# A change to a kernel

A Trainium2 kernel in raw Bass. Each change is traced through the code before it is run; then its result is given, and at the end why.

## The inputs

The reference program's inputs, by name, type and shape:

~~~text
x: float32 [8, 128, 512]
itok_B_2_6: int32 [8]
itok_Bx16_0_63: int32 [8, 16]
itok_B_207_1644: int32 [8]
condB_codebook: float32 [8]
itok_B_3_7: int32 [8]
L0_cond_W_gate: float32 [1376, 512]
L0_cond_W_up: float32 [1376, 512]
L0_cond_W_down: float32 [512, 1376]
L0_cond_A_gate: float32 [1, 16, 16, 512]
L0_cond_B_gate: float32 [1, 16, 1376, 16]
L0_cond_A_up: float32 [1, 16, 16, 512]
L0_cond_B_up: float32 [1, 16, 1376, 16]
L0_cond_A_down: float32 [1, 16, 16, 1376]
L0_cond_B_down: float32 [1, 16, 512, 16]
L1_cond_Wq: float32 [4096, 512]
L1_cond_Wk: float32 [1024, 512]
L1_cond_Wv: float32 [1024, 512]
L1_cond_Wo: float32 [512, 4096]
L1_cond_q_norm_w: float32 [128]
L1_cond_k_norm_w: float32 [128]
L1_cond_k_cache: float32 [64, 32, 8, 128]
L1_cond_v_cache: float32 [64, 32, 8, 128]
L2_cond_weight: float32 [512, 512]
L2_cond_scale_log: float32 [512, 4, 1]
L2_cond_lora_A: float32 [64, 512]
L2_cond_lora_B: float32 [512, 64]
L3_cond_weight: float32 [8, 512, 512]
~~~

## The kernel

This version passes the check below. Parts that the changes do not touch are left out, as marked.

~~~python
from contextlib import ExitStack
import numpy as np
import concourse.bass as bass
from concourse import mybir
F32 = mybir.dt.float32
F32R = mybir.dt.float32r
BF16 = mybir.dt.bfloat16
I32 = mybir.dt.int32
ALU = mybir.AluOpType
ACT = mybir.ActivationFunctionType
AX_X = mybir.AxisListType.X
P = 128
B, T, HID = 8, 128, 512
# ... lines 14 to 19 left out
HT = HALF * T
FP = FC * P
CH = FC + 1
D, HQ, HK = 128, 32, 8
REP = HQ // HK
# ... lines 25 to 27 left out
KEYS = L + T
KC = KEYS // P
SPLIT = KEYS // 2
QW = REP * D
QKV = QW + 2 * D
# ... lines 33 to 41 left out
SCALE = 1.0 / float(np.sqrt(D))
# ... lines 43 to 50 left out
LOWEST = -3.0e38
class Unit:
# ... lines 53 to 56 left out
    def exists(self):
        return self.turn is not None or 0 <= self.k < UNITS
    def back(self, n):
        return self.turn is not None or self.k >= n
# ... lines 61 to 68 left out
    def count(self, per, n):
        return self.k * per + n if self.turn is None else self.turn * (B * per) + (self.k * per + n)
# ... lines 71 to 83 left out
def p_slot(u, h):
    return 2 * (u.k % 2) + h if h < 2 else 2 + h
def rows(m):
    return P if m < FC - 1 else FTAIL
def cond_resid_kernel(nc, ins, out):
    ctx = ExitStack()
    with ctx:
        def dram(name, shape):
            return nc.dram_tensor(name, shape, F32, kind="Internal").ap()
        def sem(name):
            return ctx.enter_context(nc.semaphore(name))
        def keep(name, shape, dt=F32):
            return ctx.enter_context(nc.sbuf_tensor(name, shape, dt))
        k_pages = dram("k_pages", (B, L, HK, D))
# ... lines 98 to 103 stand in the diff
        ring1 = ctx.enter_context(nc.psum_tensor("ring1", [P, 512], F32))
        o_ps = ctx.enter_context(nc.psum_tensor("o_ps", [P, 512], F32))
        proj_ps = ctx.enter_context(nc.psum_tensor("proj_ps", [P, 512], F32))
        score_ps = [sc0, sc1]
        ring = [ring0, ring1]
        gate_ps, up_ps = o_ps[:, :], proj_ps[:, :]
        lad_ps = ring0[:, :]
        seq_ps = [sc0[:, 0, :], sc0[:, 1, :], sc1[:, 0, :], sc1[:, 1, :]]
        turn_ps = [ring1[:, :], o_ps[:, :], ring1[:, :], o_ps[:, :]] + seq_ps
        down_ps = [o_ps[:, :], proj_ps[:, :]]
        x_sb = keep("x_sb", [P, B, HID])
        rope_tab = keep("rope_tab", [P, 4, B, D])
# ... lines 116 to 120 left out
        def l0_sb(name, shape, dt=F32):
            return l0.enter_context(nc.sbuf_tensor(name, shape, dt))
# ... lines 123 to 148 left out
        nw = l0_sb("nw", [P, 3, D])
# ... lines 150 to 154 left out
        def l1_sb(name, shape, dt=F32):
            return l1.enter_context(nc.sbuf_tensor(name, shape, dt))
        stage = l1_sb("stage", [P, 2, QKV])
        wh = l1_sb("wh", [P, C, QKV], F32R)
        wl = l1_sb("wl", [P, C, QKV], F32R)
        woh = l1_sb("woh", [P, REP, HID], F32R)
        wol = l1_sb("wol", [P, REP, HID], F32R)
        k_raw = l1_sb("k_raw", [P, L])
        v_raw = l1_sb("v_raw", [P, LC, D])
        xh = l1_sb("xh", [P, B, C, T], F32R)
        xl = l1_sb("xl", [P, B, C, T], F32R)
        vh = l1_sb("vh", [P, 2, LC, D], F32R)
        vl = l1_sb("vl", [P, 2, LC, D], F32R)
        vnh = l1_sb("vnh", [P, 4, D], F32R)
        vnl = l1_sb("vnl", [P, 4, D], F32R)
# ... lines 170 to 176 stand in the diff
        k_sin = l1_sb("k_sin", [P, D])
        qTh = l1_sb("qTh", [P, 2, QW], F32R)
        qTl = l1_sb("qTl", [P, 2, QW], F32R)
        kTh = l1_sb("kTh", [P, 2, KEYS], F32R)
        kTl = l1_sb("kTl", [P, 2, KEYS], F32R)
        p_sb = l1_sb("p_sb", [P, 6, KEYS])
        pTh = l1_sb("pTh", [P, KC, QW], F32R)
        pTl = l1_sb("pTl", [P, KC, QW], F32R)
        oTh = l1_sb("oTh", [P, QW], F32R)
        oTl = l1_sb("oTl", [P, QW], F32R)
        var = l1_sb("var", [P, 2, 8])
# ... lines 188 to 195 stand in the diff
        def l2_sb(name, shape, dt=F32):
            return l2.enter_context(nc.sbuf_tensor(name, shape, dt))
        w2_raw = l2_sb("w2_raw", [P, C, HID])
        w3_raw = l2_sb("w3_raw", [P, 2, C, HID])
        x2T_h = l2_sb("x2T_h", [P, 2, C * T], F32R)
        x2T_l = l2_sb("x2T_l", [P, 2, C * T], F32R)
        x3T_h = l2_sb("x3T_h", [P, 2, C * T], F32R)
        x3T_l = l2_sb("x3T_l", [P, 2, C * T], F32R)
        w3_h = l2_sb("w3_h", [P, 2, C, HID], F32R)
        w2_h = l2_sb("w2_h", [P, C, HID], F32R)
        w2_l = l2_sb("w2_l", [P, C, HID], F32R)
        w3_l = l2_sb("w3_l", [P, 2, C, HID], F32R)
        l2.close()
        names = """idx_in xT_in lad_in lb_in lbd_in zero_set w_zero wd_zero xh_set xl_set w_hi w_lo wd_hi wd_lo wd_used lad_hi lad_lo t_masked t_hi t_lo act_f act_hi act_lo key_copied l2_in code_in nw_in len_in
        ident_set iota_set blk_set const_set w2_put w2_in w2_ready delta delta_copied sl_in scale_exp scale_inv scale_put w2_loaded
        t_done gate_up silu lad_used down x1_added
# ... lines 212 to 219 stand in the diff
        wd_in = [sem(f"wd_in_{n}") for n in range(3)]
        x_in = [sem(f"x_in_{n}") for n in range(2)]
        k_page_in = [sem(f"k_page_in_{b}") for b in range(B)]
        v_page_in = [sem(f"v_page_in_{b}") for b in range(B)]
        stage_in = [sem(f"stage_in_{n}") for n in range(2)]
        k_load = sem("k_load")
        v_load = sem("v_load")
        w3_load = [sem(f"w3_load_{n}") for n in range(2)]
        block = ctx.enter_context(nc.Block())
        def w_count(q):
            whole, n = divmod(q, CH)
            if q % 2 == 0:
# ... lines 232 to 243 left out
        def _(sp):
# ... lines 245 to 286 left out
            def load_group(g):
# ... lines 288 to 300 left out
                load(prep[:, 1, :], scale_dram[0, g, :].partition_broadcast(P), S["w2_in"])
                load(prep[:, 2, :], scale_dram[1, g, :].partition_broadcast(P), S["w2_in"])
# ... lines 303 to 342 left out
            def of_head(pages, u):
                v = pages[u.seq, :, :, :].rearrange("(c p) h d -> p c (h d)", p=P)
                return v[:, :, bass.ds(u.head * D, D)]
            def load_k(u):
# ... lines 347 to 351 left out
                for j in range(D // PSIZE):
                    sp.dma_start(k_raw[j * PSIZE:(j + 1) * PSIZE, :].rearrange("r (i c) -> r i c", c=PSIZE),
                                 pages[:, :, bass.ds(u.head * D + j * PSIZE, PSIZE)]).then_inc(k_load, 16)
            def load_v(u):
                if u.turn is None and u.k < B or u.turn is not None:
                    sp.wait_ge(v_page_in[u.seq], NPP * 16)
                if u.turn is not None or u.k >= 1:
                    sp.wait_ge(S["vl_set"], u.count(1, 0))
# ... lines 360 to 391 left out
                        load_wo(first, h)
            def load_out(u, h):
                if u.new_head():
                    if h < 2:
                        sp.wait_ge(S["wqkv_l"], u.heads(C, h + 3))
                    else:
                        sp.wait_ge(S["wo_l"], u.heads(REP, h - 1))
                    load_wo(u, h)
            def load_in(u, c):
                if u.new_head():
                    if c < 2:
                        sp.wait_ge(S["wo_l"], (u + -1).heads(REP, c + 3))
# ... lines 404 to 409 stand in the diff
                if u.exists() and (u.turn is not None or u.k > 0):
                    load_k(u)
                load_in(u + 4, 0)
                load_out(u + -1, 1)
                if (u + -1).exists() and (u.turn is not None or u.k > 1):
                    load_v(u + -1)
                load_in(u + 1, 2)
# ... lines 417 to 422 stand in the diff
            sp.wait_ge(S["kv_done"], UNITS)
            load(w2_raw[:, :, :], w2_dram, S["w2_loaded"])
            for b in range(B):
                if b >= 2:
                    sp.wait_ge(S["w3_lo"], b - 1)
                a = sp.value_load(idx[0:1, B * NPP + B + b:B * NPP + B + b + 1], min_val=0, max_val=7)
                load(w3_raw[:, b % 2, :, :], ins["W3T"][bass.ds(a, 1), :, :, :].rearrange("a p c n -> (a p) c n"), w3_load[b % 2])
            for b in range(B):
                sp.wait_ge(S["x4_added"], b + 1)
                load(out[b, :, :], x_sb[:, b, :], S["stored"])
            sp.wait_ge(S["stored"], 16 * B)
        @block.gpsimd
        def _(pool):
            pool.dma_start(scales[:, 0, :], ins["slT"].rearrange("g (a n) -> (g a) n", n=C * HID // P)).then_inc(S["sl_in"], 16)
            pool.dma_start(len_i[:, :], ins["lens"].partition_broadcast(P)).then_inc(S["len_in"], 16)
            pool.dma_start(nw[:, 2, 0:D // 2], ins["inv_freq"].partition_broadcast(P)).then_inc(S["nw_in"], 16)
            pool.dma_start(nw[:, 0, :], ins["qw"].partition_broadcast(P)).then_inc(S["nw_in"], 16)
            pool.dma_start(nw[:, 1, :], ins["kw"].partition_broadcast(P)).then_inc(S["nw_in"], 16)
# ... lines 441 to 449 left out
            pool.affine_select(out=v, in_=v, compare_op=ALU.is_ge, fill=0.0, base=0,
                               pattern=[[-RANK, B], [0, T]], channel_multiplier=1).then_inc(S["blk_set"], 1)
            pool.wait_ge(S["blk_set"], 2)
            pool.affine_select(out=v, in_=v, compare_op=ALU.is_ge, fill=0.0, base=RANK - 1,
                               pattern=[[RANK, B], [0, T]], channel_multiplier=-1).then_inc(S["blk_set"], 1)
# ... lines 455 to 459 left out
            pool.dma_start(small[:, 0:NCODE], ins["code"].partition_broadcast(P)).then_inc(S["code_in"], 16)
# ... lines 461 to 477 left out
            pool.wait_ge(S["idx_in"], 48)
            for n in range(2, 2 + 2 * EARLY):
                pool.wait_ge(S["gate_up"], 2 * n + 1)
                copy_values(8 * (n - 2), 8 * (n - 1))
            def split_v(u):
                if not u.exists():
                    return
                pool.wait_ge(S["vh_set"], u.count(1, 1))
                pool.tensor_tensor(vl[:, u.k % 2, :, :], v_raw[:, :, :], vh[:, u.k % 2, :, :].bitcast(F32), ALU.subtract
                                   ).then_inc(S["vl_set"], 1)
            def turn_and_norm(u):
                if not u.exists():
# ... lines 490 to 495 stand in the diff
                    pool.tensor_tensor(
                        dst[:, :, s, :], src[:, :, 1 - s, :],
                        rope_tab[:, 1, b, s * 64:(s + 1) * 64].unsqueeze(1).to_broadcast([P, REP, 64]),
                        ALU.mult).then_inc(S["qsin"], 1)
                pool.wait_ge(S["qsin"], u.count(2, 2))
                pool.wait_ge(S["qcos"], u.count(1, 1))
                pool.tensor_tensor(q_cos[:, :], q_cos[:, :], q_sin[:, :], ALU.add).then_inc(S["qrope"], 1)
                pool.wait_ge(S["k_copied"], u.count(1, 1))
                if u.back(1):
                    pool.wait_ge(S["ksum"], u.count(1, 0))
                for s in range(2):
                    pool.tensor_tensor(k_sin[:, s * 64:(s + 1) * 64], k_sb[:, (1 - s) * 64:(2 - s) * 64],
                                       rope_tab[:, 3, b, s * 64:(s + 1) * 64], ALU.mult).then_inc(S["ksin"], 1)
                pool.wait_ge(S["k_var"], u.count(1, 1))
                if u.back(2):
                    pool.wait_ge(S["krope"], u.count(1, -1))
                pool.tensor_tensor(rstd[:, u.k % 2, REP:REP + 1], var[:, u.k % 2, REP:REP + 1], half_neg[:, 0:1],
                                   ALU.pow).then_inc(S["k_pow"], 1)
                pool.wait_ge(S["kch"], u.count(1, 1))
                pool.tensor_tensor(kTl[:, u.k % 2, 0:L], k_turned[:, :], kTh[:, u.k % 2, 0:L].bitcast(F32), ALU.subtract
                                   ).then_inc(S["kcl"], 1)
                pool.wait_ge(S["q_var"], u.count(1, 1))
                if u.back(2):
                    pool.wait_ge(S["exped"], (u + -2).count(REP, REP))
                    pool.wait_ge(S["biased"], (u + -2).count(REP, REP))
                pool.tensor_tensor(rstd[:, u.k % 2, 0:REP], var[:, u.k % 2, 0:REP], half_neg[:, 0:REP],
# ... lines 522 to 530 left out
        def _(act_e):
# ... lines 532 to 535 left out
            def copy_delta(g):
# ... lines 537 to 539 left out
                act_e.activation(prep[:, 3, :], ring[1][:, :], ACT.Copy, scale=0.5).then_inc(S["delta_copied"], 1)
            def high_x(hf, c):
# ... lines 542 to 544 left out
                act_e.activation(xT_h[:, c, :], xT_raw[:, c, :], ACT.Copy).then_inc(S["xh_set"], 1)
            def split_w(q):
                hf, n = divmod(q, CH)
                act_e.wait_ge(w_in[q % 2], w_count(q))
                if n == 0:
                    if hf:
                        act_e.wait_ge(S["gate_up"], 2 * (hf * FC - 1))
                    for k in range(2):
                        i = act_e.activation(w_h[:, q % 2, k, 0:C, :].rearrange("p c (b r) -> p b c r", b=B),
                                             lora_factors(q % 2)[:, k, :, :, :], ACT.Copy)
# ... lines 555 to 566 left out
                act_e.activation(w_h[:, q % 2, :, 0:C, :], w_blocks(q % 2), ACT.Copy)
                act_e.activation(w_h[:, q % 2, :, C, :], lb[:, :, m * P:(m + 1) * P], ACT.Copy).then_inc(S["w_hi"], 1)
            def high_t(hf, k):
                act_e.wait_ge(S["t_masked"], 3 * hf + k + 1)
                act_e.activation(tb_h[:, k, :], tb_raw, ACT.Copy).then_inc(S["t_hi"], 1)
            def high_act(n):
                act_e.wait_ge(S["act_f"], n + 1)
                act_e.activation(act_h[:, n % FC, :], e_sb[:, n % 2, :], ACT.Copy).then_inc(S["act_hi"], 1)
# ... lines 575 to 578 left out
                act_e.activation(lad_h[:, n % 2, :].rearrange("p (b r) -> p b r", b=B), lad[:, :, n % FC, :], ACT.Copy
                                 ).then_inc(S["lad_hi"], 1)
            def split_wd(q):
# ... lines 582 to 591 left out
                act_e.activation(wd_h[:, q % 2, :], wd_source(q), ACT.Copy).then_inc(S["wd_hi"], 1)
            def split_wqkv(u, c):
                if c == 0 and u.back(1):
                    act_e.wait_ge(S["kv_done"], u.count(1, 0))
                act_e.wait_ge(stage_in[c % 2], staged(u, "in", c))
                act_e.activation(wh[:, c, :], stage[:, c % 2, :], ACT.Copy).then_inc(S["wqkv_h"], 1)
            def split_wo(u, h):
                if h == 0 and u.back(1):
                    act_e.wait_ge(S["y"], u.count(1, 0))
                act_e.wait_ge(stage_in[h % 2], staged(u, "out", h))
                act_e.activation(woh[:, h, :], stage[:, h % 2, 0:HID], ACT.Copy).then_inc(S["wo_h"], 1)
# ... lines 603 to 609 left out
            def high_x1(b):
                act_e.wait_ge(S["x1T"], b + 1)
                act_e.activation(xh[:, b, :, :], turn_ps[b].rearrange("p (c t) -> p c t", c=C),
                                 ACT.Copy).then_inc(S["x1h"], 1)
# ... lines 614 to 671 left out
                if k in (7, 9):
                    split_wo(first, k - 7)
                    split_wo(first, k - 6)
                if k in (5, 7, 9, 11):
                    high_x1(k // 2 - 2)
            def new_wqkv(u, c):
                if u.new_head():
                    split_wqkv(u, c)
            def new_wo(u, h):
                if u.new_head():
                    split_wo(u, h)
            def exp(u, h):
# ... lines 684 to 700 stand in the diff
                act_e.wait_ge(S["pt"], u.count(KC, c + 1))
                if u.back(1):
                    act_e.wait_ge(S["pv"], u.count(KC, c + 1 - KC))
                act_e.activation(pTh[:, c, :], ring[c % 2][:, :], ACT.Copy).then_inc(S["pth"], 1)
            def high_v(u):
                if not u.exists():
                    return
                act_e.wait_ge(v_load, u.count(16, 16))
                if u.back(2):
                    act_e.wait_ge(S["pv"], (u + -2).count(KC, KC))
                act_e.activation(vh[:, u.k % 2, :, :], v_raw[:, :, :], ACT.Copy).then_inc(S["vh_set"], 1)
# ... lines 712 to 721 stand in the diff
                act_e.wait_ge(S["q_done"], u.count(1, 1))
                if u.back(1):
                    act_e.wait_ge(S["qcos"], u.count(1, 0))
                    act_e.wait_ge(S["qsin"], u.count(2, 0))
                act_e.activation(q_sb[:, :], proj_ps[:, :], ACT.Copy).then_inc(S["q_copied"], 1)
            def square_q(u):
# ... lines 728 to 735 stand in the diff
                    return
                act_e.wait_ge(S["kv_done"], u.count(1, 1))
                if u.back(1):
                    act_e.wait_ge(S["kcos"], u.count(1, 0))
                    act_e.wait_ge(S["ksin"], u.count(2, 0))
                act_e.activation(k_sb[:, :], proj_ps[:, 0:D], ACT.Copy).then_inc(S["k_copied"], 1)
            def high_new_v(u):
                if not u.exists():
                    return
                act_e.wait_ge(S["kv_done"], u.count(1, 1))
                if u.back(4):
                    act_e.wait_ge(S["pv"], (u + -4).count(KC, KC))
                act_e.activation(vnh[:, u.k % 4, :], proj_ps[:, D:2 * D], ACT.Copy).then_inc(S["vnh_set"], 1)
            def square_k(u):
                if not u.exists():
# ... lines 751 to 757 stand in the diff
                    act_e.wait_ge(S["score"], (u + -2).count(REP, REP))
            def high_cached_k(u):
                if not u.exists():
                    return
                slot_free(u)
                act_e.wait_ge(S["kcT"], u.count(1, 1))
                act_e.activation(kTh[:, u.k % 2, 0:L], k_turned[:, :], ACT.Copy).then_inc(S["kch"], 1)
            def high_q(u):
                if not u.exists():
                    return
                slot_free(u)
                act_e.wait_ge(S["qT"], u.count(1, 1))
                act_e.activation(qTh[:, u.k % 2, :], ring[0][:, :], ACT.Copy).then_inc(S["qh"], 1)
            def high_new_k(u):
                if not u.exists():
                    return
                slot_free(u)
                act_e.wait_ge(S["knT"], u.count(1, 1))
                act_e.activation(kTh[:, u.k % 2, L:KEYS], ring[1][:, 0:T], ACT.Copy).then_inc(S["knh"], 1)
            def step(u):
                high_v(u + -2)
                high_o(u + -3)
                exp(u + -2, 1)
                high_q(u + -1)
                new_wqkv(u, 2)
                high_new_k(u + -1)
                exp(u + -2, 2)
# ... lines 785 to 792 stand in the diff
                    for b in range(HALF, B):
                        high_x1(b)
                high_pt(u + -2, 0)
                high_pt(u + -2, 1)
                exp(u + -1, 0)
                copy_k(u)
                high_pt(u + -2, 2)
                high_new_v(u)
                new_wqkv(u + 1, 0)
                square_k(u)
                high_pt(u + -2, 3)
                new_wo(u + -2, 2)
# ... lines 805 to 810 left out
            def high_w3(b):
# ... lines 812 to 816 left out
                act_e.activation(w3_h[:, b % 2, :, :], w3_raw[:, b % 2, :, :], ACT.Copy).then_inc(S["w3_hi"], 1)
            def high_x2(b):
# ... lines 819 to 821 left out
                act_e.activation(x2T_h[:, b % 2, :], ring[0][:, :], ACT.Copy).then_inc(S["x2T_hi"], 1)
            def high_x3(b):
# ... lines 824 to 826 left out
                act_e.activation(x3T_h[:, b % 2, :], ring[1][:, :], ACT.Copy).then_inc(S["x3T_hi"], 1)
            act_e.wait_ge(S["kv_done"], UNITS)
            act_e.wait_ge(S["w2_loaded"], 16)
            act_e.activation(w2_h[:, :, :], w2_raw[:, :, :], ACT.Copy).then_inc(S["w2_hi"], 1)
# ... lines 831 to 839 left out
        def _(pe):
# ... lines 841 to 909 left out
            def down(hf, k):
# ... lines 911 to 917 left out
                for j in range(HALF):
                    if k == 0 and hf:
                        pe.wait_ge(S["x1_added"], j + 1)
                    ts = slice(j * T, (j + 1) * T)
# ... lines 922 to 982 left out
            def project_q(u):
                if not u.exists():
                    return
                if u.back(3):
                    pe.wait_ge(S["y_added"], (u + -3).count(1, 1))
                elif u.k >= 1:
                    pe.wait_ge(S["k_copied"], u.count(1, 0))
                    pe.wait_ge(S["vnl_set"], u.count(1, 0))
                else:
                    pe.wait_ge(S["act_f"], 2 * FC)
                project(u, 0, QW, "q_done")
# ... lines 994 to 996 left out
            def project_kv(u):
# ... lines 998 to 1000 left out
                project(u, QW, 2 * D, "kv_done")
            def scores(u, h):
                if not u.exists():
                    return
                hs = slice(h * D, (h + 1) * D)
                par = u.k % 2
                if h == 0:
                    for name in ("qh", "ql", "kch", "kcl", "knh", "knl"):
                        pe.wait_ge(S[name], u.count(1, 1))
                if h >= 2 or u.back(1):
                    pe.wait_ge(S["topped"], u.count(REP, h - 1))
                else:
                    pe.wait_ge(S["x1l"], B)
                for s in range(2):
                    ks = slice(s * SPLIT, (s + 1) * SPLIT)
                    for k, (a, w) in enumerate(((qTh, kTh), (qTh, kTl), (qTl, kTh))):
                        i = mm(score_ps[h % 2][:, s, 0:SPLIT], a[:, par, hs], w[:, par, ks], start=k == 0, stop=k == 2)
                i.then_inc(S["score"], 1)
            def transpose_p(u, c):
# ... lines 1020 to 1027 stand in the diff
                    if (u + 1).exists():
                        pe.wait_ge(S["knl"], (u + 1).count(1, 1))
                else:
                    pe.wait_ge(S["ptl"], u.count(KC, c - 1))
                for h in range(REP):
                    i = nc.tensor.transpose(ring[c % 2][:, h * P:(h + 1) * P], p_sb[:, p_slot(u, h), c * P:(c + 1) * P], ident[:, :])
                i.then_inc(S["pt"], 1)
            def attend(u, c):
                if not u.exists():
                    return
                pe.wait_ge(S["ptl"], u.count(KC, c + 1))
                if c == 0:
# ... lines 1040 to 1046 stand in the diff
                    high, low = vnh[:, u.k % 4, :], vnl[:, u.k % 4, :]
                for k, (a, w) in enumerate(((high, pTh), (high, pTl), (low, pTh))):
                    i = mm(o_ps[:, :], a, w[:, c, :], start=c == 0 and k == 0, stop=c == KC - 1 and k == 2)
                i.then_inc(S["pv"], 1)
            def output(u):
                if not u.exists():
                    return
                pe.wait_ge(S["oh"], u.count(1, 1))
                pe.wait_ge(S["ol"], u.count(1, 1))
                if (u + 2).exists():
                    pe.wait_ge(S["k_copied"], (u + 2).count(1, 1))
                    pe.wait_ge(S["vnl_set"], (u + 2).count(1, 1))
                else:
                    pe.wait_ge(S["y_added"], u.count(1, 0))
                k = 0
                for h in range(REP):
                    if u.seq == 0:
                        pe.wait_ge(S["wo_h"], u.heads(REP, h + 1))
                        pe.wait_ge(S["wo_l"], u.heads(REP, h + 1))
                    hs = slice(h * D, (h + 1) * D)
                    for a, w in ((oTh, woh), (oTh, wol), (oTl, woh)):
                        i = mm(proj_ps[:, :], a[:, hs], w[:, h, :], start=k == 0, stop=k == 3 * REP - 1)
                        k += 1
                i.then_inc(S["y"], 1)
            def transpose_queries(u):
                if not u.exists():
                    return
                pe.wait_ge(S["qrope"], u.count(1, 1))
                if u.back(2):
                    pe.wait_ge(S["ptl"], (u + -2).count(KC, 5))
                elif u.k == 1:
                    pe.wait_ge(S["ql"], 1)
                for h in range(REP):
                    i = nc.tensor.transpose(ring[0][:, h * P:(h + 1) * P], q_cos[:, h * P:(h + 1) * P], ident[:, :])
                i.then_inc(S["qT"], 1)
            def transpose_new(u):
# ... lines 1083 to 1085 left out
                if u.back(2):
                    pe.wait_ge(S["ptl"], (u + -2).count(KC, 4))
# ... lines 1088 to 1113 left out
            def layer3(b):
# ... lines 1115 to 1118 left out
                three(down_ps[1], [((x3T_h[:, b % 2, c * T:(c + 1) * T], x3T_l[:, b % 2, c * T:(c + 1) * T]),
                                    (w3_h[:, b % 2, c, :], w3_l[:, b % 2, c, :])) for c in range(C)], True, True
                      ).then_inc(S["l3_done"], 1)
            def layer2(b):
# ... lines 1123 to 1127 left out
                three(down_ps[0], [((x2T_h[:, b % 2, c * T:(c + 1) * T], x2T_l[:, b % 2, c * T:(c + 1) * T]),
# ... lines 1129 to 1134 left out
            pe.wait_ge(S["ptl"], UNITS * KC)
            pe.wait_ge(S["y_added"], UNITS - B + 1)
            turn_x(0, 0, "x2T_done")
            pe.wait_ge(S["y_added"], UNITS)
# ... lines 1139 to 1148 left out
        def _(dve):
# ... lines 1150 to 1164 left out
            for b in range(B):
                i = v.tensor_scalar(ang[:, b * 64:(b + 1) * 64], nw[:, 2, 0:64], pos[:, b:b + 1], None, ALU.mult)
            then(i)
            def reduce_angles(n):
                quarter = 0.25 * n
                red = prep[:, 2 + n, :]
                then(v.tensor_scalar(turns, ang, 1.0 / TWO_PI, quarter, ALU.mult, ALU.add))
                then(v.tensor_scalar(turns, turns, ROUND, None, ALU.add))
                then(v.tensor_scalar(turns, turns, ROUND, None, ALU.subtract))
                then(v.scalar_tensor_tensor(red, turns, -PI_A, ang, ALU.mult, ALU.add))
                then(v.scalar_tensor_tensor(red, turns, -PI_B, red, ALU.mult, ALU.add))
                then(v.scalar_tensor_tensor(red, turns, -PI_C, red, ALU.mult, ALU.add))
                then(v.tensor_scalar(red, red, quarter * TWO_PI, PI_IN, ALU.add, ALU.min))
                v.tensor_scalar(red, red, -PI_IN, None, ALU.max).then_inc(S["ang_ready"], 1)
            def low_x(hf, c):
                dve.wait_ge(S["xh_set"], C * hf + c + 1)
                v.tensor_tensor(xT_l[:, c, :], xT_raw[:, c, :], xT_h[:, c, :].bitcast(F32), ALU.subtract
                                ).then_inc(S["xl_set"], 1)
            def split_w(q):
                hf, n = divmod(q, CH)
                dve.wait_ge(S["w_hi"], q + 1)
                if n == 0:
                    for k in range(2):
                        i = v.tensor_tensor(w_l[:, q % 2, k, 0:C, :].rearrange("p c (b r) -> p b c r", b=B),
                                            lora_factors(q % 2)[:, k, :, :, :],
                                            w_h[:, q % 2, k, 0:C, :].rearrange("p c (b r) -> p b c r", b=B).bitcast(F32),
                                            ALU.subtract)
# ... lines 1192 to 1194 left out
                v.tensor_tensor(w_l[:, q % 2, :, C, :], lb[:, :, m * P:(m + 1) * P], w_h[:, q % 2, :, C, :].bitcast(F32),
                                ALU.subtract)
                v.tensor_tensor(w_l[:, q % 2, :, 0:C, :], w_blocks(q % 2), w_h[:, q % 2, :, 0:C, :].bitcast(F32),
                                ALU.subtract).then_inc(S["w_lo"], 1)
# ... lines 1199 to 1201 left out
            def mask_t(hf, k):
# ... lines 1203 to 1209 left out
                v.tensor_tensor(tb_raw, src, blk[:, hf * HT:(hf + 1) * HT], ALU.mult).then_inc(S["t_masked"], 1)
            def low_t(hf, k):
                dve.wait_ge(S["t_hi"], 3 * hf + k + 1)
                v.tensor_tensor(tb_l[:, k, :], tb_raw, tb_h[:, k, :].bitcast(F32), ALU.subtract).then_inc(S["t_lo"], 1)
            def split_wd(q):
                dve.wait_ge(S["wd_hi"], q + 1)
                v.tensor_tensor(wd_l[:, q % 2, :], wd_source(q), wd_h[:, q % 2, :].bitcast(F32), ALU.subtract
# ... lines 1217 to 1221 left out
            v.reciprocal(scales[:, 1, :], scales[:, 0, :]).then_inc(S["scale_inv"], 1)
# ... lines 1223 to 1235 left out
            def masks():
                dve.wait_ge(S["key_copied"], 1)
                then(v.tensor_scalar(nw[:, 0, :], nw[:, 0, :], SCALE, None, ALU.mult))
                v.memset(mask[:, :, L:KEYS], 0.0)
                for b in range(B):
                    i = v.tensor_scalar(mask[:, b, 0:L], key, lens[:, b:b + 1], NEG, ALU.is_ge, ALU.mult)
                i.then_inc(S["mask_ready"], 1)
            def rotary_tables():
# ... lines 1244 to 1248 left out
                for n in range(2):
                    v.tensor_tensor(rope_tab[:, 2 * n, :, 0:64], cos, wide(n, 0), ALU.mult)
                    v.tensor_tensor(rope_tab[:, 2 * n, :, 64:128], cos, wide(n, 1), ALU.mult).then_inc(S["rope_ready"], 1)
                    v.tensor_tensor(rope_tab[:, 2 * n + 1, :, 64:128], sin, wide(n, 0), ALU.mult)
                    v.scalar_tensor_tensor(rope_tab[:, 2 * n + 1, :, 0:64], sin, -1.0, wide(n, 1),
                                           ALU.mult, ALU.mult).then_inc(S["rope_ready"], 1)
            code, cmax, thr = small[:, 0:NCODE], small[:, 33:34], small[:, 8:8 + NCODE - 1]
            def codebook():
# ... lines 1257 to 1259 left out
                then(v.reciprocal(cmax, cmax))
                then(v.tensor_scalar(code, code, cmax, None, ALU.mult))
                then(v.tensor_tensor(thr, small[:, 0:NCODE - 1], small[:, 1:NCODE], ALU.add))
                then(v.tensor_scalar(thr, thr, 0.5, None, ALU.mult))
            def weight2(g, part):
                w, scale, norm, delta = (prep[:, n, :] for n in range(4))
                tmp = w
                leaf = [prep[:, 4 + n, :] for n in range(4)]
                if part == 0:
# ... lines 1269 to 1271 left out
                    then(v.tensor_tensor(norm, w, norm, ALU.mult))
                elif part == 1 or part == 2:
                    if g:
                        dve.wait_ge(S["w2_put"], 16 * g)
                    for n in (2 * part - 2, 2 * part - 1):
                        t = thr[:, 2 * n:2 * n + 1]
                        v.tensor_scalar(leaf[n], norm, t, code[:, 2 * n + 1:2 * n + 2], ALU.is_gt, ALU.mult)
                        then(v.tensor_scalar(tmp, norm, t, code[:, 2 * n:2 * n + 1], ALU.is_le, ALU.mult))
# ... lines 1280 to 1284 left out
                elif part == 4:
                    then(v.tensor_tensor(tmp, leaf[0], norm, ALU.subtract))
                    then(v.tensor_tensor(tmp, tmp, norm, ALU.add))
                    then(v.tensor_tensor(tmp, tmp, scale, ALU.mult))
                    v.tensor_tensor(leaf[0], tmp, delta, ALU.add).then_inc(S["w2_ready"], 1)
            def low_act(n):
                dve.wait_ge(S["act_hi"], n + 1)
                v.tensor_tensor(act_l[:, n % FC, :], e_sb[:, n % 2, :], act_h[:, n % FC, :].bitcast(F32), ALU.subtract
                                ).then_inc(S["act_lo"], 1)
                dve.wait_ge(S["lad_hi"], n + 1)
                v.tensor_tensor(lad_l[:, n % 2, :].rearrange("p (b r) -> p b r", b=B), lad[:, :, n % FC, :],
                                lad_h[:, n % 2, :].rearrange("p (b r) -> p b r", b=B).bitcast(F32), ALU.subtract
                                ).then_inc(S["lad_lo"], 1)
            def split_wqkv(u, c):
                dve.wait_ge(S["wqkv_h"], u.heads(C, c + 1))
                v.tensor_tensor(wl[:, c, :], stage[:, c % 2, :], wh[:, c, :].bitcast(F32), ALU.subtract
                                ).then_inc(S["wqkv_l"], 1)
            def split_wo(u, h):
                dve.wait_ge(S["wo_h"], u.heads(REP, h + 1))
                v.tensor_tensor(wol[:, h, :], stage[:, h % 2, 0:HID], woh[:, h, :].bitcast(F32), ALU.subtract
                                ).then_inc(S["wo_l"], 1)
            def gated(n):
# ... lines 1307 to 1309 left out
                v.tensor_tensor(e, up_ps, e, ALU.mult).then_inc(S["act_f"], 1)
# ... lines 1311 to 1315 left out
            def low_x1(b):
                dve.wait_ge(S["x1h"], b + 1)
                v.tensor_tensor(xl[:, b, :, :], turn_ps[b].rearrange("p (c t) -> p c t", c=C),
                                xh[:, b, :, :].bitcast(F32), ALU.subtract).then_inc(S["x1l"], 1)
# ... lines 1320 to 1387 left out
            def mask_max(u, h):
                if not u.exists():
                    return
                dve.wait_ge(S["score"], u.count(REP, h + 1))
                ago = 2 if h < 2 else 1
                if u.back(ago):
                    dve.wait_ge(S["pt"], (u + -ago).count(KC, KC))
                dve.sem_inc(S["max_begun"], 1)
                v.tensor_tensor_reduce(out=p_sb[:, p_slot(u, h), :].rearrange("p (s k) -> p s k", s=2),
                                       in0=score_ps[h % 2][:, :, 0:SPLIT],
                                       in1=mask[:, u.seq, :].rearrange("p (s k) -> p s k", s=2),
                                       scale=1.0, scalar=LOWEST, op0=ALU.add, op1=ALU.max,
                                       accum_out=top[:, h:h + 1]).then_inc(S["topped"], 1)
                dve.wait_ge(S["topped"], u.count(REP, h + 1))
                if h == 0:
                    dve.wait_ge(S["q_pow"], u.count(1, 1))
                if u.back(1):
# ... lines 1405 to 1434 stand in the diff
                dve.wait_ge(S["y"], u.count(1, 1))
                v.tensor_tensor(x_sb[:, u.seq, :], x_sb[:, u.seq, :], proj_ps[:, :], ALU.add).then_inc(S["y_added"], 1)
            def cos_q(u):
                if not u.exists():
                    return
                dve.wait_ge(S["q_copied"], u.count(1, 1))
                if u.back(1):
                    dve.wait_ge(S["qT"], u.count(1, 0))
                v.tensor_tensor(q_cos[:, :].rearrange("p (h d) -> p h d", h=REP),
                                q_sb[:, :].rearrange("p (h d) -> p h d", h=REP),
                                rope_tab[:, 0, u.seq, :].unsqueeze(1).to_broadcast([P, REP, D]),
                                ALU.mult).then_inc(S["qcos"], 1)
            def mean_square_q(u):
                if not u.exists():
                    return
                par = u.k % 2
                dve.wait_ge(S["q_sq"], u.count(1, 1))
                if u.back(2):
                    dve.wait_ge(S["q_pow"], u.count(1, -1))
                v.tensor_reduce(var[:, par, 0:REP], sq_q[:, :].rearrange("p (h d) -> p h d", h=REP), AX_X, ALU.add
                                ).then_inc(S["q_ss"], 1)
                dve.wait_ge(S["q_ss"], u.count(1, 1))
                v.tensor_scalar(var[:, par, 0:REP], var[:, par, 0:REP], 1.0 / D, EPS, ALU.mult, ALU.add
                                ).then_inc(S["q_var"], 1)
            def turn_cached_k(u):
# ... lines 1460 to 1462 left out
                if u.back(1):
                    dve.wait_ge(S["kcl"], u.count(1, 0))
                v.transpose(k_turned[:, :], k_raw[:, :]).then_inc(S["kcT"], 1)
            def cos_k(u):
# ... lines 1467 to 1469 left out
                if u.back(1):
                    dve.wait_ge(S["knT"], u.count(1, 0))
                v.tensor_tensor(k_cos[:, :], k_sb[:, :], rope_tab[:, 2, u.seq, :], ALU.mult).then_inc(S["kcos"], 1)
            def mean_square_k(u):
                if not u.exists():
                    return
                par = u.k % 2
                dve.wait_ge(S["k_sq"], u.count(1, 1))
                if u.back(2):
                    dve.wait_ge(S["k_pow"], u.count(1, -1))
                v.tensor_reduce(var[:, par, REP:REP + 1], sq_k[:, :], AX_X, ALU.add).then_inc(S["k_ss"], 1)
                dve.wait_ge(S["k_ss"], u.count(1, 1))
                v.tensor_scalar(var[:, par, REP:REP + 1], var[:, par, REP:REP + 1], 1.0 / D, EPS, ALU.mult, ALU.add
                                ).then_inc(S["k_var"], 1)
            def low_new_v(u):
                if not u.exists():
                    return
                dve.wait_ge(S["vnh_set"], u.count(1, 1))
                v.tensor_tensor(vnl[:, u.k % 4, :], proj_ps[:, D:2 * D], vnh[:, u.k % 4, :].bitcast(F32), ALU.subtract
                                ).then_inc(S["vnl_set"], 1)
# ... lines 1490 to 1495 left out
            def scale_k(u):
# ... lines 1497 to 1500 left out
                v.tensor_scalar(k_cos[:, :], k_cos[:, :], rstd[:, u.k % 2, REP:REP + 1], None, ALU.mult
                                ).then_inc(S["krope"], 1)
            def low_q(u):
                if not u.exists():
                    return
                dve.wait_ge(S["qh"], u.count(1, 1))
                v.tensor_tensor(qTl[:, u.k % 2, :], ring[0][:, :], qTh[:, u.k % 2, :].bitcast(F32), ALU.subtract
                                ).then_inc(S["ql"], 1)
            def low_new_k(u):
                if not u.exists():
                    return
                dve.wait_ge(S["knh"], u.count(1, 1))
                v.tensor_tensor(kTl[:, u.k % 2, L:KEYS], ring[1][:, 0:T], kTh[:, u.k % 2, L:KEYS].bitcast(F32), ALU.subtract
# ... lines 1514 to 1524 stand in the diff
                low_pt(u + -2, 0)
                low_pt(u + -2, 1)
                cos_q(u)
                if u.turn is None and u.k == 0:
                    for b in range(HALF, B):
                        low_x1(b)
# ... lines 1531 to 1537 stand in the diff
                mean_square_k(u)
                low_pt(u + -2, 4)
                sum_k(u)
# ... lines 1541 to 1551 stand in the diff
                add_y(u + -2)
                new_wqkv(u + 1, 3)
            run_steps(dve, step)
            def add3(b):
                dve.wait_ge(S["l2_done"], b + 1)
                v.tensor_tensor(x_sb[:, b, :], x_sb[:, b, :], down_ps[0], ALU.add).then_inc(S["x3_added"], 1)
            def add4(b):
                dve.wait_ge(S["l3_done"], b + 1)
                dve.wait_ge(S["x3_added"], b + 1)
                v.tensor_tensor(x_sb[:, b, :], x_sb[:, b, :], down_ps[1], ALU.add).then_inc(S["x4_added"], 1)
            def low_w3(b):
                dve.wait_ge(S["w3_hi"], b + 1)
                v.tensor_tensor(w3_l[:, b % 2, :, :], w3_raw[:, b % 2, :, :], w3_h[:, b % 2, :, :].bitcast(F32), ALU.subtract
                                ).then_inc(S["w3_lo"], 1)
            def low_x2(b):
                dve.wait_ge(S["x2T_hi"], b + 1)
                v.tensor_tensor(x2T_l[:, b % 2, :], ring[0][:, :], x2T_h[:, b % 2, :].bitcast(F32), ALU.subtract
                                ).then_inc(S["x2T_lo"], 1)
            def low_x3(b):
                dve.wait_ge(S["x3T_hi"], b + 1)
                v.tensor_tensor(x3T_l[:, b % 2, :], ring[1][:, :], x3T_h[:, b % 2, :].bitcast(F32), ALU.subtract
                                ).then_inc(S["x3T_lo"], 1)
            dve.wait_ge(S["y_added"], UNITS)
            dve.wait_ge(S["w2_hi"], 1)
            v.tensor_tensor(w2_l[:, :, :], w2_raw[:, :, :], w2_h[:, :, :].bitcast(F32), ALU.subtract).then_inc(S["w2_lo"], 1)
# ... lines 1577 to 1588 left out
def kernel(**inputs):
# ... lines 1590 to 1600 left out
    wgu = _np.stack([blocks(g["L0_cond_W_gate"].T), blocks(g["L0_cond_W_up"].T)], axis=1)
    ad = g["L0_cond_A_down"][0].transpose(0, 2, 1)
    wq = g["L1_cond_Wq"].T.reshape(HID, HK, QW)
    wk = g["L1_cond_Wk"].T.reshape(HID, HK, D)
    wv = g["L1_cond_Wv"].T.reshape(HID, HK, D)
    arrays = {
        "x": g["x"],
        "xT": blocks(g["x"].reshape(B * T, HID).T),
# ... lines 1609 to 1613 left out
        "inv_freq": _np.float32(1.0) / _np.power(10000.0, _np.arange(0, D, 2) / D).astype(_np.float32),
        "WguT": wgu[..., :whole].reshape(P, 2 * C, FC - 1, P).transpose(2, 0, 1, 3).reshape(FC - 1, P, 2 * C * P),
        "WguTt": wgu[..., whole:].reshape(P, 2 * C, FTAIL),
        "WdT": g["L0_cond_W_down"].T,
# ... lines 1618 to 1623 left out
        "WoT": g["L1_cond_Wo"].T.reshape(HK, REP, D, HID).transpose(0, 2, 1, 3),
# ... lines 1625 to 1628 left out
        "W2T": blocks(g["L2_cond_weight"].T),
        "slT": g["L2_cond_scale_log"][:, :, 0].T,
        "la": g["L2_cond_lora_A"],
        "lbT": g["L2_cond_lora_B"].T,
# ... lines 1633 to 1638 left out
    out = nc.dram_tensor("out", (B, T, HID), F32, kind="ExternalOutput").ap()
# ... lines 1640 to 1642 left out
~~~

## The check

Each version is built for the chip and then run in the instruction-level simulator with its race detector on. The run must end, and the outputs must be finite and agree with the reference within bounds. A version can fail by a data race, a semaphore race, a deadlock, NaN or inf, wrong values, a read of memory that it has not written, or a refusal by the build. The simulator fills memory that was never written with NaN and refuses most reads of bytes that still belong to an earlier tile. The race detector takes semaphore waits and drains, with what follows from them, as order. Queue order serves between TensorE's matmuls and transposes, except in the row-tile case below; on another engine it does not order a compute instruction's write after an earlier compute instruction's read, whatever the distance. It also counts as data races, when nothing orders them, two engines on one PSUM bank and 32-partition quadrant, reads included; two matmuls from different row tiles of one tiling mode into one bank and quadrant; and two Pool instructions in which different Q7 cores both read or both write the same 16 partitions, the cores being counted from each operand's start partition. A wait on an engine's compute instruction covers its earlier compute instructions. Most reads of SBUF or PSUM bytes last written under another tensor's name are refused, padding included.

## Change 1, to the kernel above

~~~diff
--- before.py
+++ after.py
@@ -98,6 +98,7 @@
         v_pages = dram("v_pages", (B, L, HK, D))
         w2_dram = dram("w2_dram", (P, C, HID))
         scale_dram = dram("scale_dram", (2, C, HID))
+        inv_dram = dram("inv_dram", (2, REP, T))
         sc0 = ctx.enter_context(nc.psum_tensor("sc0", [P, 2, 512], F32))
         sc1 = ctx.enter_context(nc.psum_tensor("sc1", [P, 2, 512], F32))
         ring0 = ctx.enter_context(nc.psum_tensor("ring0", [P, 512], F32))
@@ -170,7 +171,7 @@
         q_sb = l1_sb("q_sb", [P, QW])
         k_sb = l1_sb("k_sb", [P, D])
         sq_q = l1_sb("sq_q", [P, QW])
-        sq_k = l1_sb("sq_k", [P, D])
+        sq_k = sq_q[:, 0:D]
         q_cos = l1_sb("q_cos", [P, QW])
         q_sin = l1_sb("q_sin", [P, QW])
         k_cos = l1_sb("k_cos", [P, D])
@@ -188,8 +189,10 @@
         rstd = l1_sb("rstd", [P, 2, 8])
         top = l1_sb("top", [P, 8])
         bias = l1_sb("bias", [P, 8])
-        total = l1_sb("total", [P, 8])
-        inv = l1_sb("inv", [P, 8])
+        total = l1_sb("total", [P, 2, REP])
+        inv = l1_sb("inv", [P, 2, REP])
+        inv_row = l1_sb("inv_row", [P, QW])
+        o_sb = q_sin
         k_turned = l1_sb("k_turned", [P, L])
         l1.close()
         l2 = ExitStack()
@@ -212,8 +215,8 @@
         step_done ang_ready sin_ready rope_ready mask_ready x1T x1h x1l wqkv_h wqkv_l wo_h wo_l
         q_done kv_done q_copied k_copied q_sq k_sq q_ss k_ss q_var k_var q_pow k_pow
         qcos qsin qrope kcos ksin ksum krope kcT qT knT kch qh knh kcl ql knl
-        score max_begun topped biased exped inverted normed_v normed_s pt pth ptl pv
-        vh_set vl_set vnh_set vnl_set oh ol y y_added
+        score max_begun topped biased exped inverted inv_put inv_in pt pth ptl pv
+        vh_set vl_set vnh_set vnl_set on oh ol y y_added
         w2_hi w2_lo w3_hi w3_lo x2T_done x2T_hi x2T_lo l2_done x3_added x3T_done x3T_hi x3T_lo l3_done x4_added stored""".split()
         S = {n: sem(n) for n in names}
         w_in = [sem(f"w_in_{n}") for n in range(2)]
@@ -404,6 +407,16 @@
                     else:
                         sp.wait_ge(S["wqkv_l"], u.heads(C, c - 1))
                     load_wqkv(u, c)
+            def spread_inv(u):
+                if not u.exists():
+                    return
+                par = u.k % 2
+                sp.wait_ge(S["inverted"], u.count(1, 1))
+                sp.dma_start(inv_dram[par].rearrange("h t -> t h"), inv[:, par, :],
+                             allow_slow_non_contiguous=True).then_inc(S["inv_put"], 16)
+                sp.wait_ge(S["inv_put"], u.count(16, 16))
+                sp.dma_start(inv_row[:, :], inv_dram[par].rearrange("h t -> (h t)").partition_broadcast(P)
+                             ).then_inc(S["inv_in"], 16)
             def step(u):
                 load_out(u + -3, 3)
                 load_out(u + -1, 0)
@@ -417,6 +430,7 @@
                 load_in(u + 1, 3)
                 load_in(u + 4, 1)
                 load_out(u + -1, 2)
+                spread_inv(u + -2)
                 if u.turn is None and u.k < B - 2:
                     copy_keys(8)
             run_steps(sp, step, LEAD)
@@ -490,6 +504,8 @@
                     return
                 b = u.seq
                 pool.wait_ge(S["q_copied"], u.count(1, 1))
+                if u.back(3):
+                    pool.wait_ge(S["ol"], (u + -3).count(1, 1))
                 src = q_sb[:, :].rearrange("p (h s d) -> p h s d", h=REP, s=2)
                 dst = q_sin[:, :].rearrange("p (h s d) -> p h s d", h=REP, s=2)
                 for s in range(2):
@@ -684,17 +700,11 @@
                 if not u.exists():
                     return
                 act_e.wait_ge(S["biased"], u.count(REP, h + 1))
-                if h == 0 and u.back(1):
-                    act_e.wait_ge(S["inverted"], u.count(REP, 0))
+                if h == 0 and u.back(2):
+                    act_e.wait_ge(S["inverted"], (u + -2).count(1, 1))
                 act_e.activation(p_sb[:, p_slot(u, h), :], p_sb[:, p_slot(u, h), :], ACT.Exp, bias=bias[:, h:h + 1],
-                                 scale=rstd[:, u.k % 2, h:h + 1], accum_out=total[:, h:h + 1]
+                                 scale=rstd[:, u.k % 2, h:h + 1], accum_out=total[:, u.k % 2, h:h + 1]
                                  ).then_inc(S["exped"], 1)
-            def normalise(u, h):
-                if not u.exists():
-                    return
-                act_e.wait_ge(S["inverted"], u.count(REP, h + 1))
-                act_e.activation(p_sb[:, p_slot(u, h), :], p_sb[:, p_slot(u, h), :], ACT.Copy,
-                                 scale=inv[:, h:h + 1]).then_inc(S["normed_s"], 1)
             def high_pt(u, c):
                 if not u.exists():
                     return
@@ -712,10 +722,10 @@
             def high_o(u):
                 if not u.exists():
                     return
-                act_e.wait_ge(S["pv"], u.count(KC, KC))
+                act_e.wait_ge(S["on"], u.count(1, 1))
                 if u.back(1):
                     act_e.wait_ge(S["y"], u.count(1, 0))
-                act_e.activation(oTh[:, :], o_ps[:, :], ACT.Copy).then_inc(S["oh"], 1)
+                act_e.activation(oTh[:, :], o_sb[:, :], ACT.Copy).then_inc(S["oh"], 1)
             def copy_q(u):
                 if not u.exists():
                     return
@@ -728,8 +738,7 @@
                 if not u.exists():
                     return
                 act_e.wait_ge(S["q_copied"], u.count(1, 1))
-                if u.back(1):
-                    act_e.wait_ge(S["q_ss"], u.count(1, 0))
+                act_e.wait_ge(S["k_ss"], u.count(1, 1))
                 act_e.activation(sq_q[:, :], q_sb[:, :], ACT.Square).then_inc(S["q_sq"], 1)
             def copy_k(u):
                 if not u.exists():
@@ -751,7 +760,7 @@
                     return
                 act_e.wait_ge(S["k_copied"], u.count(1, 1))
                 if u.back(1):
-                    act_e.wait_ge(S["k_ss"], u.count(1, 0))
+                    act_e.wait_ge(S["q_ss"], u.count(1, 0))
                 act_e.activation(sq_k[:, :], k_sb[:, :], ACT.Square).then_inc(S["k_sq"], 1)
             def slot_free(u):
                 if u.back(2):
@@ -785,8 +794,6 @@
                 new_wqkv(u, 3)
                 new_wo(u + -2, 0)
                 exp(u + -2, 3)
-                normalise(u + -2, 1)
-                normalise(u + -2, 2)
                 new_wo(u + -2, 1)
                 copy_q(u)
                 if u.turn is None and u.k == 0:
@@ -1020,8 +1027,7 @@
                 if not u.exists():
                     return
                 if c == 0:
-                    pe.wait_ge(S["normed_v"], u.count(2, 2))
-                    pe.wait_ge(S["normed_s"], u.count(2, 2))
+                    pe.wait_ge(S["exped"], u.count(REP, REP))
                     if (u + 1).exists():
                         pe.wait_ge(S["ql"], (u + 1).count(1, 1))
                 elif c == 1:
@@ -1040,7 +1046,7 @@
                     pe.wait_ge(S["vl_set"], u.count(1, 1))
                     pe.wait_ge(S["vnl_set"], u.count(1, 1))
                     if u.back(1):
-                        pe.wait_ge(S["ol"], u.count(1, 0))
+                        pe.wait_ge(S["on"], u.count(1, 0))
                 if c < LC:
                     high, low = vh[:, u.k % 2, c, :], vl[:, u.k % 2, c, :]
                 else:
@@ -1405,30 +1411,34 @@
                     dve.wait_ge(S["exped"], u.count(REP, h + 1 - REP))
                 v.tensor_scalar(bias[:, h:h + 1], top[:, h:h + 1], rstd[:, u.k % 2, h:h + 1], -1.0,
                                 ALU.mult, ALU.mult).then_inc(S["biased"], 1)
-            def invert(u, h):
-                if not u.exists():
-                    return
-                dve.wait_ge(S["exped"], u.count(REP, h + 1))
-                if (h == 1 or h == 2) and u.back(1):
-                    dve.wait_ge(S["normed_s"], u.count(2, h - 2))
-                v.reciprocal(inv[:, h:h + 1], total[:, h:h + 1]).then_inc(S["inverted"], 1)
-            def normalise(u, h):
-                if not u.exists():
-                    return
-                dve.wait_ge(S["inverted"], u.count(REP, h + 1))
-                v.tensor_scalar(p_sb[:, p_slot(u, h), :], p_sb[:, p_slot(u, h), :], inv[:, h:h + 1], None, ALU.mult
-                                ).then_inc(S["normed_v"], 1)
+            def invert(u):
+                if not u.exists():
+                    return
+                dve.wait_ge(S["exped"], u.count(REP, REP))
+                if u.back(2):
+                    dve.wait_ge(S["inv_put"], (u + -2).count(16, 16))
+                v.reciprocal(inv[:, u.k % 2, :], total[:, u.k % 2, :]).then_inc(S["inverted"], 1)
             def low_pt(u, c):
                 if not u.exists():
                     return
                 dve.wait_ge(S["pth"], u.count(KC, c + 1))
                 v.tensor_tensor(pTl[:, c, :], ring[c % 2][:, :], pTh[:, c, :].bitcast(F32), ALU.subtract
                                 ).then_inc(S["ptl"], 1)
+            def norm_o(u):
+                if not u.exists():
+                    return
+                dve.wait_ge(S["pv"], u.count(KC, KC))
+                dve.wait_ge(S["inv_in"], u.count(16, 16))
+                if (u + 2).exists():
+                    dve.wait_ge(S["qrope"], (u + 2).count(1, 1))
+                if u.back(1):
+                    dve.wait_ge(S["ol"], u.count(1, 0))
+                v.tensor_tensor(o_sb[:, :], o_ps[:, :], inv_row[:, :], ALU.mult).then_inc(S["on"], 1)
             def low_o(u):
                 if not u.exists():
                     return
                 dve.wait_ge(S["oh"], u.count(1, 1))
-                v.tensor_tensor(oTl[:, :], o_ps[:, :], oTh[:, :].bitcast(F32), ALU.subtract).then_inc(S["ol"], 1)
+                v.tensor_tensor(oTl[:, :], o_sb[:, :], oTh[:, :].bitcast(F32), ALU.subtract).then_inc(S["ol"], 1)
             def add_y(u):
                 if not u.exists():
                     return
@@ -1514,11 +1524,8 @@
                                 ).then_inc(S["knl"], 1)
             def step(u):
                 mean_square_q(u + -1)
-                invert(u + -2, 2)
-                normalise(u + -2, 0)
-                invert(u + -2, 3)
+                invert(u + -2)
                 new_wo(u + -2, 0)
-                normalise(u + -2, 3)
                 mask_max(u + -1, 0)
                 new_wo(u + -2, 1)
                 mask_max(u + -1, 1)
@@ -1531,7 +1538,6 @@
                 cos_k(u)
                 turn_cached_k(u)
                 low_pt(u + -2, 2)
-                invert(u + -1, 0)
                 low_new_v(u)
                 new_wqkv(u + 1, 0)
                 low_pt(u + -2, 3)
@@ -1541,11 +1547,11 @@
                 new_wqkv(u + 1, 1)
                 new_wo(u + -2, 2)
                 new_wo(u + -2, 3)
+                norm_o(u + -2)
                 scale_k(u)
                 low_o(u + -2)
                 mask_max(u + -1, 2)
                 low_q(u)
-                invert(u + -1, 1)
                 low_new_k(u)
                 new_wqkv(u + 1, 2)
                 mask_max(u + -1, 3)
~~~

### Trace

1. The diff, hunk by hunk.
 - `inv_dram`: a new internal DRAM tensor (2, REP, T), that is 2 x 4 x 128 fp32.
 - `sq_k` becomes `sq_q[:, 0:D]`.
 - `total` and `inv` become [P, 2, REP]. `inv_row` [P, QW] is new. `o_sb` is another Python name for `q_sin`.
 - Semaphores: `normed_v` and `normed_s` go; `inv_put`, `inv_in` and `on` come.
 - SP: `spread_inv(u)` is defined, and called as `spread_inv(u + -2)` after `load_out(u + -1, 2)`.
 - Pool: before writing `q_sin` it waits on `ol` of u-3.
 - ACT: `exp` accumulates into `total[:, u.k % 2, h]`, and `normalise` is removed. `high_o` reads `o_sb`. `square_q` waits on `k_ss`, `square_k` on `q_ss`.
 - PE: `transpose_p` waits on `exped`; `attend` waits on `on` for `o_ps`.
 - DVE: one `invert(u)` per unit, `normalise` removed, `norm_o` added before `scale_k`, and `low_o` reads `o_sb`.

2. `sq_k` inside `sq_q`. Can the two squares overwrite each other? `square_q(u)` waits `k_ss >= u.count(1, 1)`, which the reduce over `sq_k` increments. `square_k(u)` waits `q_ss >= u.count(1, 0)`, the reduce of `sq_q` for u-1. The chain is k(u), q(u), k(u+1). `square_q` does not appear in the printed ACT step up to `new_wo(u + -2, 2)`, so its call would lie in the left-out lines after `square_k(u)`. On the printed lines this aliasing is ordered.

3. `total` and `inv`, two slots. Unit 2 writes slot 0 again: `exp(2, 0)` waits `inverted` of unit 0, and the reciprocal of unit 0 has then read the slot. `invert(2)` waits `inv_put >= 16` (unit 0), so the DMA has read `inv` slot 0. `invert` waits all four `exped`, so all four columns are written before they are read.

4. `inv_row`, one buffer. May the DMA of unit u overwrite the row while `norm_o(u-1)` reads it? SP waits `inverted` of u, issued in DVE step u+2; `norm_o(u-1)` sits in DVE step u+1, so that wait covers it. The same wait covers `inv_dram[par]`, because `norm_o(u-2)` waited for `inv_in` of u-2. Between the two DMAs stands `sp.wait_ge(S["inv_put"], u.count(16, 16))`. The Trainium skill's DMA page says a dependent DMA needs the first one's full completion count, and this is that count.

5. `o_sb` is `q_sin`. `norm_o(u)` waits `qrope` of u+2, so Pool has read `q_sin` for u+2. Pool's write for u+3 waits `ol` of u, behind `oh`, so both readers of `o_sb` are done. The tensor is the same, so its bytes carry one name. The operands are DVE with one PSUM input and one SBUF input, which is legal.

6. Removed normalisation. `transpose_p(u, 0)` waits `exped >= u.count(REP, REP)`, so ACT has written the four `p_sb` slots. `mask_max` still waits on `pt` before reusing a slot. `attend` reuses `o_ps` after `on`, whose only remaining reader is `norm_o`, since `high_o` and `low_o` now read SBUF. These edges hold.

7. New waits in queues: SP. Within one SP step the order is `load_out(u + -1, 2)`, then `spread_inv(u + -2)`. Does anything ahead of the spread wait for DVE work that itself needs the spread? `load_out(w, 2)` for a unit w with `new_head()` runs
 `sp.wait_ge(S["wo_l"], u.heads(REP, h - 1))`, that is `heads(REP, 1)`.
 DVE `split_wo(u, h)` waits `wo_h >= u.heads(REP, h + 1)` and then increments `wo_l`. So `heads(REP, 1)` is the count reached when slice 0 of that head is split, which `new_wo(w, 0)` does.

8. Where does DVE issue it? `new_wo(u + -2, 0)` is in `step(u)`, so for unit w it is in DVE step w+2. ACT's `new_wo(u + -2, 0)` is likewise in ACT step w+2. SP meets `load_out(w, 2)` in SP step w+1.

9. With numbers, for the second head. B = 8, so unit 8 has `seq` 0. The first head's four slices are split before the steps (`split_wo(first, ...)`), so `wo_l` is 4 and the wait is for 5.
 - SP step 9: `load_out(8, 2)` waits `wo_l >= 5`. Behind it in the SP queue is `spread_inv(7)`.
 - DVE step 9: `norm_o(7)` runs `dve.wait_ge(S["inv_in"], u.count(16, 16))`, that is 8 x 16 = 128. The eighth increment comes only from `spread_inv(7)`.
 - DVE step 10: `new_wo(8, 0)` would raise `wo_l` to 5, but it is behind step 9.
 SP waits for DVE step 10, DVE step 9 waits for SP.

10. Could the lead of SP break the cycle? `run_steps(sp, step, LEAD)` is left out, but any lead keeps the order of calls inside `step`. SP's `step(9)` always puts `load_out(8, 2)` before `spread_inv(7)`. No other printed line increments `inv_in`, and `wo_l` is incremented only in DVE's `split_wo`. The old code tolerated this SP wait because DVE step 9 needed nothing SP issues after it: the next items, such as `load_k(10)`, are used in DVE step 10 after `new_wo(8, 0)`.

11. First trips, to see what comes earlier. For units 0 to 6, `load_out(u-1, 2)` is for units of the first head, whose slices the prologue loads and splits (`load_wo(first, h)`). `new_head()` is left out, but were it true for unit 0 the wait would be `wo_l >= 1`, already met. `spread_inv(0)` in SP step 2 waits `inverted` of unit 0, DVE step 2's second call, so it proceeds. Execution would reach unit 7.

12. Other cycle candidates. `norm_o(u-2)` now precedes `scale_k(u)` and waits for `pv` of u-2. If PE issued `transpose_new(u)` before the last `attend(u-2, ...)`, that would also hang; the PE step is left out, so nothing is concluded. `qrope` of u needs `qcos` of u, issued earlier in the same DVE step, and `ol` of u-3 from the step before.

13. Remaining places. `sq_k` frees 512 bytes and `inv_row` adds 2048, a small growth. The `allow_slow_non_contiguous` argument and the partial index `inv_dram[par]` are builder matters that no printed line contradicts.

14. Weighing: the buffers are ordered on the printed lines, but SP step 9 and DVE step 9 wait on each other at the first change of head on every schedule. No certain earlier fault was found. The forecast is a deadlock, with SP stuck on `wo_l` and DVE stuck on `inv_in`.

Verdict before the run: it deadlocks (chance of passing: 4 in 100).

### Result

The version deadlocked.

~~~text
DeadlockException: Deadlock detected!
simulate(): machine quiescent with 5 timeline(s) still parked — deadlock:
  Core 0: DVE waits for SP, SP waits for DVE.
  The program has branches, so an instruction said to be still to come may never run.
  Core 0: DVE is stuck at I-12885 (EventSemaphore, just before kernel.py:1436): inv_in (Sem195) is 112 and must be >= 128. SP I-2451 (DMACopy, kernel.py:418) would add 16, but comes 2 instructions after I-2447, where SP is stuck; 16 more instructions would add to it.
  Core 0: SP is stuck at I-2447 (DMACopy, kernel.py:369): wo_l (Sem159) is 4 and must be >= 5. DVE I-12925 (TensorTensor, kernel.py:1310) would add 1, but comes 25 instructions after I-12885, where DVE is stuck; 3 more instructions would add to it.
  Core 0: PE is stuck at I-9991 (EventSemaphore, just before kernel.py:1098): krope (Sem178) is 9 and must be >= 10. DVE I-12327 (TensorScalarPtr, kernel.py:1511) adds 1 on each pass of its loop, and DVE is stuck in that loop at I-12885; 11 more instructions would add to it.
  Core 0: ACT is stuck at I-6770 (EventSemaphore, just before kernel.py:728): on (Sem204) is 7 and must be >= 8. DVE I-12324 (TensorTensor, kernel.py:1436) adds 1 on each pass of its loop, and DVE is stuck in that loop at I-12885; 13 more instructions would add to it.
  Core 0: PL is stuck at I-5204 (EventSemaphore, just before kernel.py:537): q_var (Sem168) is 9 and must be >= 10. DVE I-12228 (TensorScalarPtr, kernel.py:1467) adds 1 on each pass of its loop, and DVE is stuck in that loop at I-12885; 12 more instructions would add to it.
~~~

## Trying a fix

Step 9 found it: SP holds at `wo_l` 4 of 5 (`load_out(8, 2)`), ahead of `spread_inv(7)`; DVE holds at `inv_in` 112 of 128, ahead of `new_wo(8, 0)`. The spread must precede that load; swapping the two calls moves no split.

~~~diff
--- before.py
+++ after.py
@@ -430,6 +430,6 @@
                 load_in(u + 1, 3)
                 load_in(u + 4, 1)
+                spread_inv(u + -2)
                 load_out(u + -1, 2)
-                spread_inv(u + -2)
                 if u.turn is None and u.k < B - 2:
                     copy_keys(8)
~~~

In SP step 9 `spread_inv(7)` needs only `inverted` of unit 7, early in DVE step 9, so `norm_o(7)` proceeds and step 10 releases `load_out(8, 2)`. `load_out(8, 3)` follows `spread_inv(8)`, whose `inverted` precedes its consumer. The loads still ahead wait for splits issued before `norm_o`. No count or space total changes. Left-out lines, and a race in the shifted buffers that the deadlock hid, remain the risk. Chance of passing: 77 in 100.

The patched version passed the check.

The run confirms that the swap cures the cycle and that the check finds no second fault; the patched version was not run on a chip. The change stays whole. At a new head `load_out` gives up nothing on the printed lines: the split that raises `wo_l` comes in DVE after `norm_o` has received the spread. No other printed SP wait needs mending. The forecast named its reliance on left-out lines as a risk.

## Why change 1 failed

The rule comes from the code and the message: an engine stopped at a wait issues nothing behind it. The old kernel had the same `wo_l` wait, but the inverse did not go through SP, so DVE reached `step(10)`. A chip would hang too, since the Trainium skill's page on debugging hangs lists unsatisfiable semaphore waits as a cause; not run on hardware.

The trace in hindsight. Steps 8 and 9 decided it, and they hold. Step 10 met the left-out `run_steps` and `LEAD` with an argument from call order inside `step`, which the result bears out. Steps 2 and 11 rest partly on left-out lines, `square_q`'s call and `new_head()`. Step 12 left open whether `norm_o` ahead of `scale_k` hangs on `pv`; the patched version keeps that order and passes, so it does not. Step 13's doubts about the builder are settled as well, since the program was built and ran.

To carry over. When a change routes a value through another engine's in-order instruction queue, here that of SP, check each wait ahead of the new instruction in that queue: none may need, directly or through other engines, work that is issued only after the value has arrived, and the count should be run at the trip where a conditional wait first becomes active, here the first new head.
